# A change to a kernel

A Trainium2 kernel in raw Bass. Each change is traced through the code before it is run; then its result is given, and at the end why.

## The inputs

From the reference program:

~~~python
kernel_name = 'mk_xattn_ffn_d2_seqx_r4_a03c29'
~~~

The reference program's inputs, by name, type and shape:

~~~text
x: float32 [32, 128, 256]
ctx_1024: float32 [32, 128, 256]
mask_1x1xSxS2_ik1: int32 [1, 1, 128, 128]
L0_xattn_Wg: float32 [256, 8]
L0_xattn_bg: float32 [8]
L0_xattn_W1: float32 [8, 256, 1024]
L0_xattn_b1: float32 [8, 1024]
L0_xattn_W2: float32 [8, 1024, 256]
L0_xattn_b2: float32 [8, 256]
L0_ffn_wg: float32 [256, 8]
L0_ffn_w1: float32 [8, 256, 1024]
L0_ffn_b1: float32 [8, 1024]
L0_ffn_w2: float32 [8, 1024, 256]
L0_ffn_b2: float32 [8, 256]
L1_xattn_wq_w: float32 [256, 256]
L1_xattn_wq_b: float32 [256]
L1_xattn_wk_w: float32 [256, 256]
L1_xattn_wk_b: float32 [256]
L1_xattn_wv_w: float32 [256, 256]
L1_xattn_wv_b: float32 [256]
L1_xattn_wo_w: float32 [256, 256]
L1_xattn_wo_b: float32 [256]
L1_ffn_w_gate: float32 [768, 256]
L1_ffn_w_up: float32 [768, 256]
L1_ffn_w_down: float32 [256, 768]
~~~

## The kernel

This version passes the check below. Parts that the changes do not touch are left out, as marked.

~~~python
import concourse.bass as bass
from concourse import mybir
from contextlib import ExitStack, contextmanager
F32 = mybir.dt.float32
F16 = mybir.dt.float16
I32 = mybir.dt.int32
I16 = mybir.dt.int16
U16 = mybir.dt.uint16
ALU = mybir.AluOpType
ACT = mybir.ActivationFunctionType
AX_X = mybir.AxisListType.X
P = 128
WEIGHT_SCALE = 64.0
ROUND = 1.5 * 2.0**23
EPS = 1e-05
# ... lines 16 to 18 left out
    def sem(n):
        held.append(nc.alloc_semaphore(name=f"{name}_{n}"))
        return held[-1]
# ... lines 22 to 24 left out
class Order:
# ... lines 26 to 31 left out
    def tick(self, instruction):
        instruction.then_inc(self.semaphore, 1)
        self.count = self.count + 1
    def wait(self):
        self.engine.wait_ge(self.semaphore, self.count)
# ... lines 37 to 43 left out
def staggered(engine, count, *steps):
# ... lines 45 to 51 left out
    start, end = 1 + (behind + 1) // 2, (count - ahead) // 2
# ... lines 53 to 58 left out
def layernorm_scales(dve, order, x_all, stats, mean_var, var, rstd, rtmp, s_var, s_root):
    V = dve
    T = x_all.shape[1]
    for t in range(T):
        order.tick(V.bn_stats(stats[:, t, :], x_all[:, t, :]))
    order.wait()
    for t in range(T):
        order.tick(V.bn_aggr(mean_var[:, t, :], stats[:, t, :]))
    order.wait()
    V.tensor_scalar(var[:], mean_var[:, :, 1], EPS, None, ALU.add).then_inc(s_var, 1)
    dve.wait_ge(s_root, 1)
    order(V.reciprocal(rstd[:], rstd[:]))
    order(V.tensor_tensor(rtmp[:], rstd[:], rstd[:], ALU.mult))
    order(V.tensor_tensor(rtmp[:], rtmp[:], var[:], ALU.mult))
    order(V.tensor_scalar(rtmp[:], rtmp[:], -0.5, 1.5, ALU.mult, ALU.add))
    order(V.tensor_tensor(rstd[:], rstd[:], rtmp[:], ALU.mult))
def broadcast_rows(ap, rows, n):
    return bass.AP(tensor=ap.tensor, offset=ap.offset, ap=[[0, rows], [1, n]])
def experts(nc, name, x, gate_source, wg, bg, w1, b1, w2, b2, x_sum, normed, choices, capacity):
    tokens, D = x.shape
    E = wg.shape[1]
    F = w1.shape[2]
    T, DC, FC = tokens // P, D // P, F // P
# ... lines 82 to 93 left out
    with ExitStack() as ctx:
        sem = ctx.enter_context(stage_semaphores(nc, name))
        def sb(n, shape, dt):
            return ctx.enter_context(nc.sbuf_tensor(f"{name}_{n}", shape, dt))
# ... lines 98 to 102 left out
        x_all = sb("x_all", [P, T, D], F32)
# ... lines 104 to 134 left out
        before = sb("before", [P, P], F16)
# ... lines 136 to 143 left out
        shift = sb("shift", [P, T], F32)
        stats = sb("stats", [P, T, 6], F32)
        mean_var = sb("mean_var", [P, T, 2], F32)
        rstd = sb("rstd", [P, T], F32)
        rtmp = sb("rtmp", [P, T], F32)
# ... lines 149 to 155 left out
        first = sb("first", [P, T], F32)
# ... lines 157 to 179 left out
        s_var = sem("variances"); s_root = sem("roots"); s_normed = sem("normed"); s_scales = sem("norm_scales"); s_stored = sem("normed_stored"); s_begun = sem("x_sum_begun")
# ... lines 181 to 248 left out
        def _(pool):
# ... lines 250 to 276 left out
            def add(q, i, k):
# ... lines 278 to 312 left out
        def _(pe):
# ... lines 314 to 320 left out
            def gate_transposes(g):
# ... lines 322 to 325 left out
                for c in range(DC):
                    for k in range(GC):
                        mm = nc.tensor.transpose(h_ps[:, 2 * (g % 2) + c, k * P:(k + 1) * P],
                                                 gate_all[:, g * GC + k, c * P:(c + 1) * P], ident[:])
                mm.then_inc(s_tr, 1)
            def gate_logits(g):
# ... lines 332 to 334 left out
                for c in range(DC):
                    mm = nc.tensor.matmul(xT_ps[g % 2][0:E, :], wg_sb[:, c, :], gateT[g % 2][:, c, :], start=(c == 0), stop=(c == DC - 1))
                mm.then_inc(s_lg, 1)
            def logits_back(g):
                pe.wait_ge(s_lgc, g + 1)
                for k in range(GC):
                    t = g * GC + k
                    mm = nc.tensor.transpose(lg[:, t * E:(t + 1) * E], lgT[g % 2][:, k * P:(k + 1) * P], ident[0:E, 0:E])
# ... lines 343 to 356 left out
            for c in range(choices):
                pe.wait_ge(s_pick, c + 1)
                for t in range(T):
                    mm = nc.tensor.matmul(table, pick_lane[c][:, t, :], pick_tile[c][:, t, :], start=(c == 0 and t == 0),
# ... lines 361 to 435 left out
        def _(act):
# ... lines 437 to 449 left out
            for g in range(GROUPS):
# ... lines 451 to 453 left out
                if gate_source is None and g == 3:
                    act.wait_ge(s_var, 1)
                    nc.scalar.activation(rstd[:], rtmp[:], ACT.Sqrt).then_inc(s_root, 1)
            logits_copy(GROUPS - 1)
            def normalise(first_tile, end):
                for t in range(first_tile, end):
                    mm = nc.scalar.activation(x_all[:, t, :], x_all[:, t, :], ACT.Identity, bias=shift[:, t:t + 1], scale=rstd[:, t:t + 1])
                return mm
            if gate_source is not None:
                act.wait_ge(s_var, 1)
                nc.scalar.activation(rstd[:], rtmp[:], ACT.Sqrt).then_inc(s_root, 1)
# ... lines 465 to 470 left out
            if choices == 2:
                nc.scalar.activation(weight[1][:], rtmp[:], ACT.Exp).then_inc(s_exp, 1)
# ... lines 473 to 505 left out
        def split_lo(dve, e):
            for c in range(CPE):
                dve.wait_ge(s_hi, e * CPE + c + 1)
                nc.vector.scalar_tensor_tensor(w_lo[:, e, c, :], staged[c][:], WEIGHT_SCALE, w_hi[:, e, c, :],
                                               ALU.mult, ALU.subtract).then_inc(s_split, 1)
        @block.vector
        def _(dve):
# ... lines 513 to 518 left out
            order.wait()
            for t in range(T):
                order.tick(V.bn_aggr(mean_var[:, t, :], stats[:, t, :]))
            order.wait()
            V.tensor_scalar(rtmp[:], mean_var[:, :, 1], EPS, None, ALU.add).then_inc(s_var, 1)
            dve.wait_ge(s_root, 1)
# ... lines 525 to 529 left out
            if gate_source is not None:
                V.scalar_tensor_tensor(shift[:], mean_var[:, :, 0], -1.0, rstd[:], ALU.mult, ALU.mult).then_inc(s_scales, 1)
            else:
# ... lines 533 to 537 left out
                order.wait()
# ... lines 539 to 584 left out
            order.wait()
# ... lines 586 to 611 left out
            def softmax_of_two():
# ... lines 613 to 618 left out
                V.tensor_tensor(by_token[:], by_token[:], work, ALU.add).then_inc(s_wts, 1)
# ... lines 620 to 639 left out
            def x_low(q, i):
# ... lines 641 to 644 left out
                V.tensor_copy(weight_of_slot[:, bass.ds(2 * j, 2)], xg[i][:, :, bass.ds(e + D, 1)].rearrange("p k a -> p (k a)")).then_inc(s_wc[p], 1)
                V.tensor_tensor(xT_lo[p][:].rearrange("p c t -> p (c t)"), xT_ps[p][:],
                                xT_hi[p][:].rearrange("p c t -> p (c t)"), ALU.subtract).then_inc(s_xl[p], 1)
            def hidden_split(m, p):
                for b in range(4):
# ... lines 650 to 656 left out
                    V.tensor_tensor(lo, part, hi, ALU.subtract).then_inc(s_hl[p], 1)
            def result(m, p, i):
# ... lines 659 to 661 left out
                V.scalar_tensor_tensor(y[p], y_ps[p][:].rearrange("p (k d) -> p k d", k=2), 1 / WEIGHT_SCALE,
                                       b2_all[:, bass.ds(e, 1), :].to_broadcast([P, 2, D]), ALU.mult, ALU.add).then_inc(s_yb[p], 1)
# ... lines 664 to 685 left out
                hidden_split(m, p)
                result(m - 1 + p, 1 - p, j - 1)
            result(M - 1, 1, NT - 1)
def this(engine, semaphores, m, p):
# ... lines 690 to 696 stand in the diff
    H = 16
    DK = D // H
    HC = H // 2
    V1 = DK + 1
    QS = WEIGHT_SCALE * float(DK) ** 0.5
    assert D == 2 * P and DK == 16
    with ExitStack() as ctx:
        sem = ctx.enter_context(stage_semaphores(nc, name))
        def sb(n, shape, dt):
            return ctx.enter_context(nc.sbuf_tensor(f"{name}_{n}", shape, dt))
        def pb(n, shape, dt):
            return ctx.enter_context(nc.psum_tensor(f"{name}_{n}", shape, dt))
# ... lines 709 to 722 left out
        stats = sb("stats", [P, B, 6], F32)
        mean_var = sb("mean_var", [P, B, 2], F32)
        rstd = sb("rstd", [P, B], F32)
        var = sb("var", [P, B], F32)
        rtmp = sb("rtmp", [P, B], F32)
# ... lines 728 to 737 left out
        top = sb("top", [P, H], F32)
        prob = sb("prob", [P, H, P], F32)
        probT = sb("probT", [P, H, P], F32)
        rsum = sb("rsum", [P, H], F32)
# ... lines 742 to 747 stand in the diff
        oT_ps = pb("oT_ps", [P, 512], F32)
        s_x = [sem(f"x_quarter{q}_loaded") for q in range(4)]; s_c = two("context_loaded"); s_w = sem("weights_loaded")
        s_pool = sem("pool_order"); s_dve = sem("dve_order"); s_const = sem("constants")
        s_var = sem("variance"); s_root = sem("root"); s_prep = sem("dve_prepared")
        s_wt = two("weights_transposed"); s_wh = two("weights_hi"); s_wl = two("weights_lo")
# ... lines 753 to 758 left out
        s_s = [two(f"scores{r}") for r in range(2)]
        s_top = [two(f"top{r}") for r in range(2)]; s_mask = [two(f"masked{r}") for r in range(2)]
        s_sub = [two(f"shifted{r}") for r in range(2)]; s_exp = [two(f"exp{r}") for r in range(2)]
        s_pt = [two(f"prob_transposed{r}") for r in range(2)]; s_pT = [two(f"probT{r}_ready") for r in range(2)]
# ... lines 763 to 768 stand in the diff
        def slots(engine, slot, between=None):
            def run(group, i):
                def on(step, distance, *args):
                    j = i + distance
                    if isinstance(group, int) and not 0 <= 4 * group + j < B:
                        return
                    step(2 * group + j // 2, j % 2, j % 4, *args)
                slot(on)
            first, last_ = 1, B // 4 - 1
            for group in (-1, 0):
                for i in range(4):
                    run(group, i)
                    if between is not None:
                        between(4 * group + i)
            with engine.Fori(first, last_) as group:
                for i in range(4):
# ... lines 785 to 790 stand in the diff
            for i, w in enumerate((wq, wk, wv, wo)):
                sp.dma_start(w_rows[:, i], w.rearrange("(c p) d -> p c d", p=P)).then_inc(s_w, 16)
            for i, b in enumerate((bq, bk, bv, bo)):
                sp.dma_start(biases[:, i, :], broadcast_rows(b, P, D)).then_inc(s_w, 16)
            sp.dma_start(mask_sb[:], mask.rearrange("a b q k -> (a b q) k")).then_inc(s_w, 16)
            def load(m):
                for p in range(2):
                    free(sp, s_tp[p], m)
                    sp.dma_start(c_in[p][:], context[bass.ds((2 * m + p) * P, P), :]).then_inc(s_c[p], 16)
            load(0)
# ... lines 801 to 806 stand in the diff
        def _(pool):
            order = Order(pool, s_pool)
            order(nc.gpsimd.memset(ident[:], 0.0))
            order(nc.gpsimd.memset(ident16[:], 0.0))
# ... lines 811 to 816 left out
            pool.wait_ge(s_w, 16 * 9)
            def batch(m, p):
                b = 2 * m + p
                this(pool, s_xn, m, p)
                row = x_all[:, bass.ds(b, 1), :].rearrange("p a d -> p (a d)")
                nc.gpsimd.tensor_tensor(row, row, biases[:, 3, :], ALU.add).then_inc(s_xb[p], 1)
                this(pool, s_qh, m, p)
                q2 = q32[:].rearrange("p (h d) -> p h d", h=H).unsqueeze(2).to_broadcast([P, H, 2, DK])
                nc.gpsimd.tensor_tensor(q_parts[:, :, 2:4, :], q2, q_parts[:, :, 0:2, :], ALU.subtract).then_inc(s_ql[p], 1)
                this(pool, s_kh, m, p)
                k2 = k32[:].rearrange("p (h d) -> p h d", h=H).unsqueeze(2).to_broadcast([P, H, 2, DK])
                nc.gpsimd.tensor_tensor(k_parts[:, :, 1:4:2, :], k2, k_parts[:, :, 0:4:2, :], ALU.subtract).then_inc(s_kl[p], 1)
            def pair(m):
# ... lines 830 to 835 stand in the diff
            pe.wait_ge(s_w, 16 * 9)
            for i in range(4):
                p = i % 2
                if i >= 2:
                    pe.wait_ge(s_wl[p], i // 2)
                for r in range(DC):
                    for c in range(DC):
                        mm = nc.tensor.transpose(front[p][:, (c * DC + r) * P:(c * DC + r + 1) * P],
                                                 w_rows[:, i, r, c * P:(c + 1) * P], ident[:])
                mm.then_inc(s_wt[p], 1)
            pe.wait_ge(s_prep, 1)
            def front_in(m, p, i):
                this(pe, s_xn, m, p)
# ... lines 849 to 852 left out
                for c in range(DC):
                    mm = nc.tensor.transpose(front[0][:, (2 + c) * P:(3 + c) * P], c_in[p][:, c * P:(c + 1) * P], ident[:])
                mm.then_inc(s_tp[p], 1)
            def front_products(m, p, i):
                this(pe, s_tl, m, p)
                for c in range(DC):
# ... lines 859 to 862 left out
                    mm = nc.tensor.matmul(out, a_lo, wT_hi[:, 0, c, :], start=False, stop=(c == DC - 1))
                mm.then_inc(s_q[p], 1)
                last(pe, s_kT, m, p)
                for c in range(DC):
# ... lines 867 to 869 left out
                    mm = nc.tensor.matmul(front[1][:], a_lo, kvT_hi[:, c, :], start=False, stop=(c == DC - 1))
                mm.then_inc(s_kv[p], 1)
            def front_transposes(m, p, i):
                this(pe, s_ql, m, p)
                for c in range(HC):
                    mm = nc.tensor.transpose(front[0][:].bitcast(F16)[:, c * P:(c + 1) * P],
                                             q_parts[:, 2 * c:2 * c + 2].rearrange("p h k d -> p (h k d)"), ident16[:])
                mm.then_inc(s_qt[p], 1)
                this(pe, s_kl, m, p)
                this(pe, s_v32, m, p)
                for c in range(HC):
                    mm = nc.tensor.transpose(front[1][:].bitcast(F16)[:, c * P:(c + 1) * P],
                                             k_parts[:, 2 * c:2 * c + 2].rearrange("p h k d -> p (h k d)"), ident16[:])
                mm.then_inc(s_kt[p], 1)
            def scores(m, p, i, r):
# ... lines 885 to 889 left out
                for c in range(HC):
                    mm = nc.tensor.matmul(S[:, r, c, :], qT[p][rows, c, :], kT[p][rows, c, :], start=True, stop=True)
                mm.then_inc(s_s[r][p], 1)
            def prob_transposes(m, p, i, r):
                this(pe, s_exp[r], m, p)
                for c in range(HC):
                    mm = nc.tensor.transpose(S[:, r, c, :], prob[:, r * HC + c, :], ident[:])
                mm.then_inc(s_pt[r][p], 1)
            def value_products(m, p, i, r):
# ... lines 899 to 901 left out
                for c in range(HC):
                    h = r * HC + c
                    mm = nc.tensor.matmul(out_ps[:, h * V1:(h + 1) * V1], probT[:, h, :], v32[i][:, 2 * c + r, :],
                                          start=True, stop=True)
                if r == 1:
                    mm.then_inc(s_pv[p], 1)
            def out_transposes(m, p, i):
                this(pe, s_o, m, p)
                last(pe, s_done, m, p)
                for c in range(DC):
                    mm = nc.tensor.transpose(oT_ps[:, c * P:(c + 1) * P], o32[:, c * P:(c + 1) * P], ident[:])
                mm.then_inc(s_ot[p], 1)
            def out_product(m, p, i):
                this(pe, s_ol, m, p)
                for c in range(DC):
# ... lines 917 to 919 left out
                    mm = nc.tensor.matmul(out, oT_lo[:, c, :], wT_hi[:, 3, c, :], start=False, stop=(c == DC - 1))
                mm.then_inc(s_out[p], 1)
# ... lines 922 to 935 left out
        def _(act):
            A = nc.scalar
            for i in range(4):
                p = i % 2
                act.wait_ge(s_wt[p], i // 2 + 1)
                A.activation(wT_hi[:, i].rearrange("p c d -> p (c d)"), front[p][:], ACT.Copy, scale=WEIGHT_SCALE).then_inc(s_wh[p], 1)
            def root(tiles):
                A.activation(rstd[:, tiles], var[:, tiles], ACT.Sqrt).then_inc(s_root, 1)
            act.wait_ge(s_var, 1)
            root(slice(0, QB))
            def between(n):
                if n == 2:
                    act.wait_ge(s_var, 2)
                    root(slice(QB, B))
            def front_in(m, p, i):
                this(act, s_tp, m, p)
                A.activation(inT_hi[:].rearrange("p c t -> p (c t)"), front[0][:], ACT.Copy).then_inc(s_th[p], 1)
            def front_high(m, p, i):
                this(act, s_q32, m, p)
                q2 = q32[:].rearrange("p (h d) -> p h d", h=H).unsqueeze(2).to_broadcast([P, H, 2, DK])
                A.activation(q_parts[:, :, 0:2, :], q2, ACT.Copy).then_inc(s_qh[p], 1)
                this(act, s_k32, m, p)
                k2 = k32[:].rearrange("p (h d) -> p h d", h=H).unsqueeze(2).to_broadcast([P, H, 2, DK])
                A.activation(k_parts[:, :, 0:4:2, :], k2, ACT.Copy).then_inc(s_kh[p], 1)
            def query_copy(m, p, i):
                this(act, s_qt, m, p)
                A.activation(qT[p][:].rearrange("p c t -> p (c t)"), front[0][:].bitcast(F16), ACT.Copy).then_inc(s_qT[p], 1)
            def key_copy(m, p, i):
                this(act, s_kt, m, p)
                A.activation(kT[p][:].rearrange("p c t -> p (c t)"), front[1][:].bitcast(F16), ACT.Copy).then_inc(s_kT[p], 1)
            def exps(m, p, i, r):
                this(act, s_sub[r], m, p)
                part = prob[:, r * HC:(r + 1) * HC, :]
                A.activation(part, part, ACT.Exp).then_inc(s_exp[r][p], 1)
            def prob_copy(m, p, i, r):
                this(act, s_pt[r], m, p)
                A.activation(probT[:, r * HC:(r + 1) * HC, :], S[:, r], ACT.Copy).then_inc(s_pT[r][p], 1)
            def out_high(m, p, i):
                this(act, s_ot, m, p)
                A.activation(oT_hi[:].rearrange("p c t -> p (c t)"), oT_ps[:, 0:D], ACT.Copy).then_inc(s_oh[p], 1)
# ... lines 976 to 987 left out
        def _(dve):
            V = nc.vector
            order = Order(dve, s_dve)
            dve.wait_ge(s_w, 16 * 9)
            for i in range(4):
                p = i % 2
                dve.wait_ge(s_wh[p], i // 2 + 1)
                V.scalar_tensor_tensor(wT_lo[:, i].rearrange("p c d -> p (c d)"), front[p][:], WEIGHT_SCALE,
                                       wT_hi[:, i].rearrange("p c d -> p (c d)"), ALU.mult, ALU.subtract).then_inc(s_wl[p], 1)
# ... lines 997 to 1008 left out
            def variances(tiles):
                order.wait()
                for t in range(tiles.start, tiles.stop):
                    order.tick(V.bn_aggr(mean_var[:, t, :], stats[:, t, :]))
                order.wait()
                V.tensor_scalar(var[:, tiles], mean_var[:, tiles, 1], EPS, None, ALU.add).then_inc(s_var, 1)
            def scales(tiles, n):
                dve.wait_ge(s_root, n)
                r, w = rstd[:, tiles], rtmp[:, tiles]
                order(V.reciprocal(r, r))
                order(V.tensor_tensor(w, r, r, ALU.mult))
                order(V.tensor_tensor(w, w, var[:, tiles], ALU.mult))
                order(V.tensor_scalar(w, w, -0.5, 1.5, ALU.mult, ALU.add))
# ... lines 1022 to 1026 left out
            def between(n):
                if -1 <= n <= 1:
                    statistics(n + 2)
                if n == 2:
# ... lines 1031 to 1036 stand in the diff
                V.tensor_scalar(xn[:], x_all[:, bass.ds(b, 1), :].rearrange("p a d -> p (a d)"),
                                mean_var[:, bass.ds(b, 1), 0], rstd[:, bass.ds(b, 1)], ALU.subtract, ALU.mult).then_inc(s_xn[p], 1)
            def front_low(m, p, i):
                this(dve, s_th, m, p)
                V.tensor_tensor(inT_lo[:].rearrange("p c t -> p (c t)"), front[0][:],
                                inT_hi[:].rearrange("p c t -> p (c t)"), ALU.subtract).then_inc(s_tl[p], 1)
            def front_bias(m, p, i):
                this(dve, s_q, m, p)
                last(dve, s_kl, m, p)
                last(dve, s_ql, m, p)
                V.scalar_tensor_tensor(q32[:], front[0][:, 0:D], 1 / QS, biases[:, 0, :], ALU.mult, ALU.add).then_inc(s_q32[p], 1)
                this(dve, s_kv, m, p)
                V.scalar_tensor_tensor(k32[:], front[1][:, 0:D], 1 / WEIGHT_SCALE, biases[:, 1, :], ALU.mult, ALU.add).then_inc(s_k32[p], 1)
            def value_bias(m, p, i):
# ... lines 1051 to 1056 stand in the diff
                dve.sem_inc(s_go)
                V.copy_predicated(S[:, r], masked[:].unsqueeze(1).to_broadcast(wide),
                                  tiny[:].unsqueeze(1).to_broadcast(wide)).then_inc(s_mask[r][p], 1)
                this(dve, s_mask[r], m, p)
                V.tensor_reduce(top[:, r * HC:(r + 1) * HC], S[:, r], AX_X, ALU.max).then_inc(s_top[r][p], 1)
            def softmax_shift(m, p, i, r):
                this(dve, s_top[r], m, p)
                last(dve, s_pt[r], m, p)
                V.tensor_tensor(prob[:, r * HC:(r + 1) * HC, :], S[:, r],
                                top[:, r * HC:(r + 1) * HC].unsqueeze(2).to_broadcast(wide), ALU.subtract).then_inc(s_sub[r][p], 1)
            def divide(m, p, i):
                this(dve, s_pv, m, p)
                o = out_ps[:, 0:H * V1].rearrange("p (r c v) -> p r c v", r=2, v=V1)
                V.reciprocal(rsum[:].rearrange("p (r c) -> p r c", r=2), o[:, :, :, DK]).then_inc(s_rs[p], 1)
                this(dve, s_rs, m, p)
                last(dve, s_ot, m, p)
                V.tensor_tensor(o32[:].rearrange("p (c r d) -> p r c d", r=2, d=DK), o[:, :, :, 0:DK],
                                rsum[:].rearrange("p (r c) -> p r c", r=2).unsqueeze(3).to_broadcast([P, 2, HC, DK]),
                                ALU.mult).then_inc(s_o[p], 1)
            def out_low(m, p, i):
                this(dve, s_oh, m, p)
                V.tensor_tensor(oT_lo[:].rearrange("p c t -> p (c t)"), oT_ps[:, 0:D],
                                oT_hi[:].rearrange("p c t -> p (c t)"), ALU.subtract).then_inc(s_ol[p], 1)
            def finish(m, p, i):
                b = 2 * m + p
                this(dve, s_out, m, p)
                this(dve, s_xb, m, p)
                row = x_all[:, bass.ds(b, 1), :].rearrange("p a d -> p (a d)")
                V.scalar_tensor_tensor(row, oT_ps[:, D:2 * D], 1 / WEIGHT_SCALE, row, ALU.mult, ALU.add).then_inc(s_done[p], 1)
            def slot(on):
                on(front_low, 1)
                on(normalise, 2)
                on(softmax_top, 0, 0)
                on(front_bias, 1)
                on(softmax_shift, 0, 0)
                on(out_low, -2)
                on(value_bias, 1)
                on(softmax_top, 0, 1)
# ... lines 1095 to 1116 stand in the diff
    CW = 2048
    WIDE = COLS // CW
    NP = TG * IC
    BANKS = 4
# ... lines 1121 to 1123 left out
    SIG_TOP = 65535.0 / 65536.0
    with ExitStack() as ctx:
        sem = ctx.enter_context(stage_semaphores(nc, name))
        def sb(n, shape, dt):
# ... lines 1128 to 1134 stand in the diff
        y_all = flat[:, y_at:COLS].rearrange("p (t d) -> p t d", d=D)
        yT = sb("yT", [P, 2, DC, tokens], F16)
        yT_hi, yT_lo = yT[:, 0], yT[:, 1]
        guT_hi = sb("guT_hi", [P, 2, DC, I], F16)
        guT_lo = sb("guT_lo", [P, 2, DC, I], F16)
        dT_hi = sb("dT_hi", [P, IC, D], F16)
# ... lines 1141 to 1147 stand in the diff
        rtmp = sb("rtmp", [P, T], F32)
        NB = W // BLOCK
        b_scale = sb("b_scale", [P, NB], F32)
        b_inv = sb("b_inv", [P, NB], F32)
        maxes = sb("maxes", [P, 2, NP], F32)
        step_max = sb("step_max", [P, T], F32)
        largest = sb("largest", [P, 5], F32)
        reduced = sb("reduced", [P, 5], F32)
        scale = sb("scale", [P, 5], F32)
# ... lines 1157 to 1162 left out
        w_in = [flat[:, 0:W], u_all[:].rearrange("p b n -> p (b n)")[:, 0:W], work[:, 2:4].rearrange("p a c -> p (a c)")[:, 0:W]]
# ... lines 1164 to 1166 left out
        wide = [work[:, 2 * p:2 * p + 2, :].rearrange("p a c -> p (a c)") for p in range(2)]
        later = yT[:].rearrange("p h c t -> p (h c t)").bitcast(F32).rearrange("p (n c) -> p n c", c=CW)
        LB = 4
        parts = [[yT[:, h, p, 0:GW // 2].rearrange("p (c t) -> p c t", c=IC) for p in range(2)] for h in range(2)]
# ... lines 1171 to 1177 stand in the diff
        s_pr = sem("product_in_bank"); s_ev = sem("bank_copied"); s_um = sem("up_max_taken")
        s_us = [sem(f"up{i}_stored") for i in range(UB)]
        s_g = {k: sem("gate_" + k) for k in ("rounded", "sigmoid", "sig", "product", "max")}
        s_later = [sem(f"later{i}_loaded") for i in range(LB)]
# ... lines 1182 to 1185 left out
        BIG_X, BIG_GATE, BIG_UP, BIG_GATED, BIG_O = range(5)
        def weight_group(i, j):
            if i < 2:
                return [w_in[i][:, c * D + d * P:c * D + d * P + P] for c in (2 * j, 2 * j + 1) for d in range(DC)]
            return [w_in[i][:, r * I + c * P:r * I + c * P + P] for c in (2 * j, 2 * j + 1) for r in range(DC)]
# ... lines 1191 to 1194 left out
        WG = IC // 2
# ... lines 1196 to 1200 left out
            return flat[:, i * CW:(i + 1) * CW]
        def pair_of_tiles(q):
            g, h = divmod(q, 2)
            return flat[:, g * GW:(g + 1) * GW].rearrange("p (c t) -> p c t", c=IC)[:, :, h * 2 * P:(h + 1) * 2 * P]
# ... lines 1205 to 1212 stand in the diff
                sp.dma_start(up_raw[:, n * N:(n + 1) * N], u_out[n % UB]).then_inc(s_us[n % UB], 16)
            for b in range(UB):
                sp.wait_ge(s_us[b], 16 * (NP // UB))
            sp.wait_ge(s_pr, 2 * NP)
            for i in range(WIDE):
                free(sp, s_o["product"], i - LB + 1)
                sp.dma_start(later[:, i % LB, :], up_raw[:, i * CW:(i + 1) * CW]).then_inc(s_later[i % LB], 16)
# ... lines 1220 to 1226 left out
        def _(pool):
# ... lines 1228 to 1231 left out
            nc.gpsimd.memset(round_c[:], ROUND).then_inc(s_const, 1)
            for n, col in enumerate((BIG_X, BIG_GATE, BIG_UP, BIG_GATED, BIG_O)):
                pool.wait_ge(s_big, n + 1)
                nc.gpsimd.partition_all_reduce(reduced[:, col:col + 1], largest[:, col:col + 1], P,
                                               bass.bass_isa.ReduceOp.max).then_inc(s_red, 1)
        @block.tensor
        def _(pe):
# ... lines 1239 to 1246 stand in the diff
                    mm = nc.tensor.transpose(ps[n % 2][:, k * P:(k + 1) * P], part, ident[:])
                mm.then_inc(s_wt, 1)
            def tokens_in(q):
                pe.wait_ge(s_t, q + 1)
                if q >= 2:
                    pe.wait_ge(s_ql, q - 1)
                for t in range(2):
                    for c in range(DC):
                        mm = nc.tensor.transpose(ps[2 + q % 2][:, (2 * c + t) * P:(2 * c + t + 1) * P],
                                                 rounded[q % 2][:, t * D + c * P:t * D + (c + 1) * P], ident[:])
                mm.then_inc(s_qt, 1)
            def product(i, g, c0):
# ... lines 1259 to 1263 left out
                for c in range(DC):
# ... lines 1265 to 1267 left out
                    mm = nc.tensor.matmul(bank, lo, y_at_g[0][:, c], start=False, stop=(c == DC - 1))
                mm.then_inc(s_pr, 1)
# ... lines 1270 to 1273 left out
            pe.wait_ge(s_wl, WG)
# ... lines 1275 to 1282 left out
            pe.wait_ge(s_wl, 3 * WG)
# ... lines 1284 to 1286 left out
            for q in range(PAIRS):
# ... lines 1288 to 1291 left out
                for t in range(2):
                    bank = ps[q % 2][:, t * D:(t + 1) * D]
                    rows_t = slice(t * P, (t + 1) * P)
                    for c in range(IC):
                        nc.tensor.matmul(bank, hi[:, c, rows_t], dT_hi[:, c, :], start=(c == 0 and t == 0), stop=False, skip_group_check=True)
                        nc.tensor.matmul(bank, hi[:, c, rows_t], dT_lo[:, c, :], start=False, stop=False, skip_group_check=True)
                        mm = nc.tensor.matmul(bank, lo[:, c, rows_t], dT_hi[:, c, :], start=False, stop=(c == IC - 1), skip_group_check=True)
                mm.then_inc(s_d["product"], 1)
        @block.scalar
        def _(act):
            A = nc.scalar
            act.wait_ge(s_var, 1)
            A.activation(rstd[:], var[:], ACT.Sqrt).then_inc(s_root, 1)
            act.wait_ge(s_const, 2)
            def weights_hi(i, j):
# ... lines 1307 to 1309 left out
                A.activation(weight_parts(i, j, guT_hi, dT_hi), bank, ACT.Copy, scale=WEIGHT_SCALE).then_inc(s_wh, 1)
            def round_tokens(q):
                if q >= 2:
                    act.wait_ge(s_qt, q - 1)
                A.activation(rounded[q % 2][:, 0:2 * D], flat[:, y_at + q * 2 * D:y_at + (q + 1) * 2 * D], ACT.Identity,
                             bias=round_c[:], scale=to_int[:, 0:1]).then_inc(s_t, 1)
            def tokens_hi(q):
                act.wait_ge(s_qt, q + 1)
                A.activation(yT_hi[:, :, q * 2 * P:(q + 1) * 2 * P],
                             low16(ps[2 + q % 2][:]).rearrange("p (c t) -> p c t", c=DC), ACT.Copy).then_inc(s_qh, 1)
            def evict_gate(g, c0):
                n = g * IC + c0
                act.wait_ge(s_pr, n + 1)
                A.activation(gate_at(g, c0), ps[4 + n % BANKS][:], ACT.Copy).then_inc(s_ev, 1)
            def evict_up(n):
                act.wait_ge(s_pr, NP + n + 1)
                if n >= UB:
                    act.wait_ge(s_us[n % UB], 16 * (n // UB))
                    act.wait_ge(s_um, n - UB + 1)
# ... lines 1329 to 1334 stand in the diff
            for q in range(2):
                tokens_hi(q)
            for g in range(TG):
# ... lines 1338 to 1349 left out
                if g >= 2:
                    weights_hi(1 + (g - 2) // WG, (g - 2) % WG)
            def round_gate(i):
                A.activation(step(i), step(i), ACT.Identity, bias=round_c[:], scale=to_int[:, 1:2]).then_inc(s_g["rounded"], 1)
            def sigmoid(i):
# ... lines 1355 to 1357 left out
                A.activation(sig[i % SB], low16(step(i)), ACT.Sigmoid, scale=scale[:, 1:2]).then_inc(s_g["sigmoid"], 1)
# ... lines 1359 to 1366 left out
            def round_up(i):
                act.wait_ge(s_later[i % LB], 16 * (i // LB + 1))
                A.activation(later[:, i % LB, :], later[:, i % LB, :], ACT.Identity, bias=round_c[:],
                             scale=to_int[:, 2:3]).then_inc(s_o["up_rounded"], 1)
            def round_gated(i):
                A.activation(wide_step(i), wide_step(i), ACT.Identity, bias=round_c[:], scale=to_int[:, 3:4]).then_inc(s_o["rounded"], 1)
# ... lines 1373 to 1379 left out
            def round_product(q):
                if q >= 2:
                    act.wait_ge(s_d["lo"], q - 1)
                A.activation(wide[q % 2][:, 0:GW // 2].rearrange("p (c t) -> p c t", c=IC), pair_of_tiles(q),
                             ACT.Identity, bias=round_c[:], scale=to_int[:, 4:5]).then_inc(s_d["rounded"], 1)
            def product_hi(q):
# ... lines 1386 to 1388 left out
                A.activation(parts[0][q % 2].rearrange("p c t -> p (c t)"), low16(wide[q % 2][:, 0:GW // 2]), ACT.Copy).then_inc(s_d["hi"], 1)
# ... lines 1390 to 1393 left out
                    round_product(q + 1)
                product_hi(q)
        @block.vector
# ... lines 1397 to 1409 stand in the diff
                    dve.wait_ge(s_w[i], 16)
                    order(V.tensor_reduce(b_scale[:], blocks, AX_X, ALU.max, apply_absolute_value=True))
                    order(V.tensor_scalar(b_scale[:], b_scale[:], 1 / WQMAX, 1e-12, ALU.mult, ALU.max))
                    order(V.reciprocal(b_inv[:], b_scale[:]))
                if k == 1:
                    order(V.tensor_tensor(blocks, blocks, b_inv[:].unsqueeze(2).to_broadcast([P, NB, BLOCK]), ALU.mult))
                if k == 2:
# ... lines 1417 to 1423 stand in the diff
                bank = ps[n % 2][:].rearrange("p (c r q) -> p c r q", c=2, r=DC)
                for c in range(2):
                    ins = V.scalar_tensor_tensor(weight_parts(i, j, guT_lo, dT_lo)[:, c], bank[:, c], WEIGHT_SCALE,
                                                 weight_parts(i, j, guT_hi, dT_hi)[:, c], ALU.mult, ALU.subtract)
                ins.then_inc(s_wl, 1)
            def new_scale(c, unit):
                big = reduced[:, c:c + 1]
                if unit is not None:
                    order(V.tensor_scalar(tmp[:, c:c + 1], big, unit, None, ALU.mult))
                    big = tmp[:, c:c + 1]
                order(V.tensor_scalar(scale[:, c:c + 1], big, 1 / QMAX, 1e-12, ALU.mult, ALU.max))
                order(V.reciprocal(to_int[:, c:c + 1], scale[:, c:c + 1]))
                if unit is not None:
                    order(V.tensor_scalar(to_int[:, c:c + 1], to_int[:, c:c + 1], unit, None, ALU.mult))
            def tokens_lo(q):
# ... lines 1439 to 1451 stand in the diff
            for g in range(TG):
                for c0 in range(IC):
                    n = g * IC + c0
                    dve.wait_ge(s_ev, n + 1)
                    order.tick(V.tensor_reduce(maxes[:, 0, n:n + 1], gate_at(g, c0), AX_X, ALU.max, apply_absolute_value=True))
                    if g + 1 < TG and c0 in (1, 3):
                        tokens_lo(2 * g + 2 + c0 // 2)
                if g < 4:
                    for k in (2 * g, 2 * g + 1):
                        dequantise(1 + k // 4, k % 4)
                if g >= 2:
                    weights_lo(1 + (g - 2) // WG, (g - 2) % WG)
            order.wait()
            V.tensor_reduce(largest[:, BIG_GATE:BIG_GATE + 1], maxes[:, 0, :], AX_X, ALU.max).then_inc(s_big, 1)
# ... lines 1466 to 1468 left out
            order(V.tensor_scalar(unit[:, 1:2], scale[:, 1:2], 2.0**-16, None, ALU.mult))
            def sigmoid_integers(i):
                dve.wait_ge(s_g["sigmoid"], i + 1)
                V.tensor_scalar(sig[i % SB], sig[i % SB], SIG_TOP, SIG_ROUND, ALU.min, ALU.add).then_inc(s_g["sig"], 1)
# ... lines 1473 to 1476 left out
            def gated_max(i):
                dve.wait_ge(s_g["product"], i + 1)
                V.tensor_reduce(step_max[:, i:i + 1], step(i), AX_X, ALU.max, apply_absolute_value=True).then_inc(s_g["max"], 1)
            for i in range(STEPS):
# ... lines 1481 to 1484 left out
                for n in (2 * i, 2 * i + 1):
                    dve.wait_ge(s_ev, NP + n + 1)
                    V.tensor_reduce(maxes[:, 1, n:n + 1], u_out[n % UB], AX_X, ALU.max, apply_absolute_value=True).then_inc(s_um, 1)
            dve.wait_ge(s_um, NP)
            V.tensor_reduce(largest[:, BIG_UP:BIG_UP + 1], maxes[:, 1, :], AX_X, ALU.max).then_inc(s_big, 1)
# ... lines 1490 to 1494 left out
            V.tensor_reduce(largest[:, BIG_GATED:BIG_GATED + 1], step_max[:, 0:STEPS], AX_X, ALU.max).then_inc(s_big, 1)
# ... lines 1496 to 1509 left out
            order.wait()
            V.tensor_reduce(largest[:, BIG_O:BIG_O + 1], step_max[:, 0:WIDE], AX_X, ALU.max).then_inc(s_big, 1)
# ... lines 1512 to 1515 left out
            def product_lo(q):
                dve.wait_ge(s_d["hi"], q + 1)
                V.tensor_tensor(parts[1][q % 2].rearrange("p c t -> p (c t)"), low16(wide[q % 2][:, 0:GW // 2]),
                                parts[0][q % 2].rearrange("p c t -> p (c t)"), ALU.subtract).then_inc(s_d["lo"], 1)
            def add_to_x(q):
# ... lines 1521 to 1523 left out
                V.scalar_tensor_tensor(u_out[q % 2], ps[q % 2][:], tmp[:, 4:5],
                                       x_all[:, 2 * q:2 * q + 2, :].rearrange("p a d -> p (a d)"), ALU.mult, ALU.add).then_inc(s_d["out"], 1)
# ... lines 1526 to 1530 left out
def two_layers(nc, x, context, mask, e2, e1, attn, ffn, out):
    tokens, D = x.shape
    E = e1["wg"].shape[1]
    I = ffn["w_gate"].shape[0]
    x_sum = nc.dram_tensor("x_sum", (tokens + P, D), F32, kind="Internal").ap()
    normed = nc.dram_tensor("normed", (tokens + P, D + E), F32, kind="Internal").ap()
    up_raw = nc.dram_tensor("up_raw", (P, I // P * tokens), F32, kind="Internal").ap()
# ... lines 1538 to 1546 stand in the diff
         "L1_xattn_wq_w", "L1_xattn_wq_b", "L1_xattn_wk_w", "L1_xattn_wk_b",
         "L1_xattn_wv_w", "L1_xattn_wv_b", "L1_xattn_wo_w", "L1_xattn_wo_b",
         "L1_ffn_w_gate", "L1_ffn_w_up", "L1_ffn_w_down"]
def kernel(**inputs):
# ... lines 1551 to 1555 left out
    for name in NAMES:
        array = np.ascontiguousarray(inputs[name])
        arrays[f"in_{name}"] = array
        a[name] = nc.dram_tensor(f"in_{name}", array.shape, mybir.dt.from_np(array.dtype), kind="ExternalInput").ap()
    shape = inputs["x"].shape
    out = nc.dram_tensor("out", shape, F32, kind="ExternalOutput").ap()
# ... lines 1562 to 1571 left out
~~~

## The check

Each version is built for the chip and then run in the instruction-level simulator with its race detector on. The run must end, and the outputs must be finite and agree with the reference within bounds. A version can fail by a data race, a semaphore race, a deadlock, NaN or inf, wrong values, a read of memory that it has not written, or a refusal by the build. The simulator fills memory that was never written with NaN and refuses most reads of bytes that still belong to an earlier tile. The race detector takes semaphore waits and drains, with what follows from them, as order. Queue order serves between TensorE's matmuls and transposes, except in the row-tile case below; on another engine it does not order a compute instruction's write after an earlier compute instruction's read, whatever the distance. It also counts as data races, when nothing orders them, two engines on one PSUM bank and 32-partition quadrant, reads included; two matmuls from different row tiles of one tiling mode into one bank and quadrant; and two Pool instructions in which different Q7 cores both read or both write the same 16 partitions, the cores being counted from each operand's start partition. A wait on an engine's compute instruction covers its earlier compute instructions. Most reads of SBUF or PSUM bytes last written under another tensor's name are refused, padding included.

## Change 1, to the kernel above

~~~diff
--- before.py
+++ after.py
@@ -690,7 +690,9 @@
     engine.wait_ge(semaphores[p], m + 1)
 def last(engine, semaphores, m, p):
     free(engine, semaphores[1 - p], m + p)
-def attention(nc, name, x_all, x_sum, context, mask, wq, bq, wk, bk, wv, bv, wo, bo):
+BLOCK = 32
+WQMAX = 7.0
+def attention(nc, name, x_all, out_stats, gate_rows, w_gate, x_sum, context, mask, wq, bq, wk, bk, wv, bv, wo, bo):
     B = x_all.shape[1]
     D = x_all.shape[2]
     DC = D // P
@@ -742,6 +744,10 @@
         o32 = sb("o32", [P, D], F32)
         oT_hi = sb("oT_hi", [P, DC, P], F16)
         oT_lo = sb("oT_lo", [P, DC, P], F16)
+        NB = gate_rows.shape[1] // BLOCK
+        gate_blocks = gate_rows.rearrange("p (b k) -> p b k", k=BLOCK)
+        g_scale = sb("g_scale", [P, NB], F32)
+        g_inv = sb("g_inv", [P, NB], F32)
         S = pb("S", [P, 2, HC, P], F32)
         front = [pb(f"front{i}", [P, 512], F32) for i in range(2)]
         out_ps = pb("out_ps", [P, 512], F32)
@@ -763,6 +769,7 @@
         s_pv = two("pv_product"); s_rs = two("rsum_ready"); s_o = two("o32_ready")
         s_ot = two("o_transposed"); s_oh = two("oT_hi_ready"); s_ol = two("oT_lo_ready")
         s_out = two("out_product"); s_done = two("batch_done")
+        s_gate = sem("gate_rows_loaded"); s_gscale = sem("gate_scales_ready"); s_gq = sem("gate_weights_quantised")
         s_go = sem("dve_goes_on")
         M = B // 2
         QB = B // 4
@@ -785,6 +792,8 @@
                     run(group, i)
             for i in range(8):
                 run(last_, i)
+                if between is not None:
+                    between(4 * last_ + i)
         block = ctx.enter_context(nc.Block())
         @block.sync
         def _(sp):
@@ -801,6 +810,7 @@
             x_tiles = x_sum.rearrange("(t p) d -> p t d", p=P)
             for q in range(4):
                 sp.dma_start(x_all[:, q * QB:(q + 1) * QB, :], x_tiles[:, q * QB:(q + 1) * QB, :]).then_inc(s_x[q], 16)
+            sp.dma_start(gate_rows.rearrange("p (c d) -> p c d", d=D), w_gate.rearrange("(c p) d -> p c d", p=P)).then_inc(s_gate, 16)
             with sp.Fori(1, M) as m:
                 load(m)
         @block.gpsimd
@@ -830,6 +840,13 @@
                 for p in range(2):
                     batch(m, p)
             each(pool, M, pair)
+            pool.wait_ge(s_gscale, 1)
+            nc.gpsimd.tensor_tensor(gate_blocks, gate_blocks, g_inv[:].unsqueeze(2).to_broadcast([P, NB, BLOCK]), ALU.mult).then_inc(s_gq, 1)
+            pool.wait_ge(s_gq, 1)
+            nc.gpsimd.tensor_scalar(gate_blocks, gate_blocks, ROUND, -ROUND, ALU.add, ALU.add).then_inc(s_gq, 1)
+            pool.wait_ge(s_gq, 2)
+            nc.gpsimd.tensor_tensor(gate_blocks, gate_blocks, g_scale[:].unsqueeze(2).to_broadcast([P, NB, BLOCK]), ALU.mult).then_inc(s_gq, 1)
+            pool.wait_ge(s_gq, 3)
         @block.tensor
         def _(pe):
             pe.wait_ge(s_const, 7)
@@ -1031,6 +1048,11 @@
                     variances(slice(QB, B))
                 if n == 3:
                     scales(slice(QB, B), 2)
+                if n == 4 * (B // 4 - 1):
+                    dve.wait_ge(s_gate, 16)
+                    order(V.tensor_reduce(g_scale[:], gate_blocks, AX_X, ALU.max, apply_absolute_value=True))
+                    order(V.tensor_scalar(g_scale[:], g_scale[:], 1 / WQMAX, 1e-12, ALU.mult, ALU.max))
+                    V.reciprocal(g_inv[:], g_scale[:]).then_inc(s_gscale, 1)
             def normalise(m, p, i):
                 b = 2 * m + p
                 last(dve, s_tp, m, p)
@@ -1051,6 +1073,11 @@
                 this(dve, s_kv, m, p)
                 V.scalar_tensor_tensor(v32[i][:, :, 0:DK], front[1][:, D:2 * D].rearrange("p (h d) -> p h d", h=H), 1 / WEIGHT_SCALE,
                                        biases[:, 2, :].rearrange("p (h d) -> p h d", h=H), ALU.mult, ALU.add).then_inc(s_v32[p], 1)
+            def row_statistics(m, p, i):
+                this(dve, s_done, m, p)
+                b = 2 * m + p
+                V.bn_stats(out_stats[:, bass.ds(b, 1), :].rearrange("p a d -> p (a d)"),
+                           x_all[:, bass.ds(b, 1), :].rearrange("p a d -> p (a d)"))
             wide = [P, HC, P]
             def softmax_top(m, p, i, r):
                 this(dve, s_s[r], m, p)
@@ -1095,22 +1122,22 @@
                 on(finish, -2)
                 on(softmax_shift, 0, 1)
                 on(divide, -1)
+                on(row_statistics, -3)
             slots(dve, slot, between)
             for p in range(2):
                 dve.wait_ge(s_done[p], M)
 def low16(ap):
     return ap.bitcast(I16).rearrange("p (n two) -> p n two", two=2)[:, :, 0]
-def gated_ffn(nc, name, x_all, w_gate, w_up, w_down, up_raw, out):
+def gated_ffn(nc, name, x_all, stats, act_all, I, w_up, w_down, up_raw, out):
     T, D = x_all.shape[1], x_all.shape[2]
     tokens = T * P
-    I = w_gate.shape[0]
     DC, IC = D // P, I // P
-    BLOCK = 32
-    WQMAX = 7.0
     QMAX = 2.0**15 - 1
     N = 512
     TG = tokens // N
     GW = IC * N
+    ON_ACT = 22
+    MAX_AT = (7, 15, ON_ACT - 1)
     COLS = TG * GW
     CB = 1024
     STEPS = COLS // CB
@@ -1128,7 +1155,6 @@
             return ctx.enter_context(nc.sbuf_tensor(f"{name}_{n}", shape, dt))
         def pb(n, shape, dt):
             return ctx.enter_context(nc.psum_tensor(f"{name}_{n}", shape, dt))
-        act_all = sb("act_all", [P, COLS], F32)
         flat = act_all[:]
         W = IC * D
         y_at = COLS - T * D
@@ -1141,7 +1167,7 @@
         dT_lo = sb("dT_lo", [P, IC, D], F16)
         ident = sb("ident", [P, P], F32)
         round_c = sb("round_c", [P, 1], F32)
-        stats = sb("stats", [P, T, 6], F32)
+        shift = sb("shift", [P, T], F32)
         mean_var = sb("mean_var", [P, T, 2], F32)
         rstd = sb("rstd", [P, T], F32)
         var = sb("var", [P, T], F32)
@@ -1171,7 +1197,7 @@
         ps = [pb(f"ps{i}", [P, N], F32) for i in range(8)]
         s_w = [sem(f"rows{i}_loaded") for i in range(3)]
         s_const = sem("constants"); s_pool = sem("pool_order"); s_dve = sem("dve_order")
-        s_var = sem("variance"); s_root = sem("root")
+        s_var = sem("variance"); s_root = sem("root"); s_shift = sem("norm_scales"); s_norm = sem("tiles_normalised")
         s_deq = sem("weights_dequantised"); s_wt = sem("weights_transposed"); s_wh = sem("weights_hi"); s_wl = sem("weights_lo")
         s_big = sem("largest_ready"); s_red = sem("largest_reduced"); s_scale = sem("scales_ready")
         s_t = sem("x_rounded"); s_qt = sem("x_transposed"); s_qh = sem("yT_hi_ready"); s_ql = sem("yT_lo_ready")
@@ -1205,8 +1231,7 @@
         block = ctx.enter_context(nc.Block())
         @block.sync
         def _(sp):
-            for i, w in enumerate((w_gate, w_up)):
-                sp.dma_start(w_in[i].rearrange("p (c d) -> p c d", d=D), w.rearrange("(c p) d -> p c d", p=P)).then_inc(s_w[i], 16)
+            sp.dma_start(w_in[1].rearrange("p (c d) -> p c d", d=D), w_up.rearrange("(c p) d -> p c d", p=P)).then_inc(s_w[1], 16)
             sp.dma_start(w_in[2].rearrange("p (c i) -> p c i", i=I), w_down.rearrange("(c p) i -> p c i", p=P)).then_inc(s_w[2], 16)
             for n in range(NP):
                 sp.wait_ge(s_ev, NP + n + 1)
@@ -1239,8 +1264,8 @@
             pe.wait_ge(s_const, 2)
             def weights(i, j):
                 n = i * WG + j
-                if j == 0:
-                    pe.wait_ge(s_deq, i + 1)
+                if i > 0 and j == 0:
+                    pe.wait_ge(s_deq, i)
                 if n >= 2:
                     pe.wait_ge(s_wl, n - 1)
                 for k, part in enumerate(weight_group(i, j)):
@@ -1329,6 +1354,11 @@
                 A.activation(u_out[n % UB], ps[4 + (NP + n) % BANKS][:], ACT.Copy).then_inc(s_ev, 1)
             for j in range(WG):
                 weights_hi(0, j)
+            act.wait_ge(s_shift, 1)
+            for t in range(ON_ACT):
+                mm = A.activation(y_all[:, t, :], x_all[:, t, :], ACT.Identity, bias=shift[:, t:t + 1], scale=rstd[:, t:t + 1])
+                if t in MAX_AT:
+                    mm.then_inc(s_norm, 1)
             act.wait_ge(s_scale, 1)
             for q in range(2):
                 round_tokens(q)
@@ -1397,13 +1427,17 @@
         def _(dve):
             V = nc.vector
             order = Order(dve, s_dve)
-            layernorm_scales(dve, order, x_all, stats, mean_var, var, rstd, rtmp, s_var, s_root)
             for t in range(T):
-                order.tick(V.tensor_scalar(y_all[:, t, :], x_all[:, t, :], mean_var[:, t, 0:1], rstd[:, t:t + 1],
-                                           ALU.subtract, ALU.mult))
+                order.tick(V.bn_aggr(mean_var[:, t, :], stats[:, t, :]))
             order.wait()
-            order(V.tensor_reduce(step_max[:, 0:T], y_all, AX_X, ALU.max, apply_absolute_value=True))
-            V.tensor_reduce(largest[:, BIG_X:BIG_X + 1], step_max[:, 0:T], AX_X, ALU.max).then_inc(s_big, 1)
+            V.tensor_scalar(var[:], mean_var[:, :, 1], EPS, None, ALU.add).then_inc(s_var, 1)
+            dve.wait_ge(s_root, 1)
+            order(V.reciprocal(rstd[:], rstd[:]))
+            order(V.tensor_tensor(rtmp[:], rstd[:], rstd[:], ALU.mult))
+            order(V.tensor_tensor(rtmp[:], rtmp[:], var[:], ALU.mult))
+            order(V.tensor_scalar(rtmp[:], rtmp[:], -0.5, 1.5, ALU.mult, ALU.add))
+            order(V.tensor_tensor(rstd[:], rstd[:], rtmp[:], ALU.mult))
+            V.scalar_tensor_tensor(shift[:], mean_var[:, :, 0], -1.0, rstd[:], ALU.mult, ALU.mult).then_inc(s_shift, 1)
             def dequantise(i, k):
                 blocks = w_in[i].rearrange("p (b k) -> p b k", k=BLOCK)
                 if k == 0:
@@ -1417,7 +1451,7 @@
                     order(V.tensor_scalar(blocks, blocks, ROUND, -ROUND, ALU.add, ALU.add))
                 if k == 3:
                     V.tensor_tensor(blocks, blocks, b_scale[:].unsqueeze(2).to_broadcast([P, NB, BLOCK]), ALU.mult).then_inc(s_deq, 1)
-                    dve.wait_ge(s_deq, i + 1)
+                    dve.wait_ge(s_deq, i)
             def weights_lo(i, j):
                 n = i * WG + j
                 dve.wait_ge(s_wh, n + 1)
@@ -1439,13 +1473,23 @@
                 dve.wait_ge(s_qh, q + 1)
                 V.tensor_tensor(yT_lo[:, :, q * 2 * P:(q + 1) * 2 * P], low16(ps[2 + q % 2][:]).rearrange("p (c t) -> p c t", c=DC),
                                 yT_hi[:, :, q * 2 * P:(q + 1) * 2 * P], ALU.subtract).then_inc(s_ql, 1)
-            for k in range(4):
-                dequantise(0, k)
+            def largest_of(first, end):
+                order.tick(V.tensor_reduce(step_max[:, first:end], y_all[:, first:end, :], AX_X, ALU.max, apply_absolute_value=True))
+            for j in range(WG):
+                weights_lo(0, j)
+            for t in range(ON_ACT, T):
+                order.tick(V.tensor_scalar(y_all[:, t, :], x_all[:, t, :], mean_var[:, t, 0:1], rstd[:, t:t + 1],
+                                           ALU.subtract, ALU.mult))
+            order.wait()
+            largest_of(ON_ACT, T)
+            for n, end in enumerate(MAX_AT):
+                dve.wait_ge(s_norm, n + 1)
+                largest_of(MAX_AT[n - 1] + 1 if n else 0, end + 1)
+            order.wait()
+            V.tensor_reduce(largest[:, BIG_X:BIG_X + 1], step_max[:, 0:T], AX_X, ALU.max).then_inc(s_big, 1)
             dve.wait_ge(s_red, 1)
             new_scale(0, None)
             V.nop().then_inc(s_scale, 1)
-            for j in range(WG):
-                weights_lo(0, j)
             for q in range(2):
                 tokens_lo(q)
             order(V.tensor_scalar(unit[:, 0:1], scale[:, 0:1], 1 / WEIGHT_SCALE, None, ALU.mult))
@@ -1538,9 +1582,11 @@
     experts(nc, "top2", x, context, e2["wg"], e2["bg"], e2["w1"], e2["b1"], e2["w2"], e2["b2"], x_sum, normed, 2, None)
     experts(nc, "top1", x_sum[0:tokens], None, e1["wg"], None, e1["w1"], e1["b1"], e1["w2"], e1["b2"], x_sum, normed, 1,
             tokens // E)
-    with nc.sbuf_tensor("x_held", [P, tokens // P, D], F32) as x_held:
-        attention(nc, "attn", x_held, x_sum[0:tokens], context, mask, **attn)
-        gated_ffn(nc, "ffn", x_held, ffn["w_gate"], ffn["w_up"], ffn["w_down"], up_raw, out)
+    with nc.sbuf_tensor("x_held", [P, tokens // P, D], F32) as x_held, \
+            nc.sbuf_tensor("stats_held", [P, tokens // P, 6], F32) as stats_held, \
+            nc.sbuf_tensor("ffn_act_all", [P, I // P * tokens], F32) as act_all:
+        attention(nc, "attn", x_held, stats_held, act_all[:, 0:I // P * D], ffn["w_gate"], x_sum[0:tokens], context, mask, **attn)
+        gated_ffn(nc, "ffn", x_held, stats_held, act_all, I, ffn["w_up"], ffn["w_down"], up_raw, out)
 NAMES = ["x", "ctx_1024", "mask_1x1xSxS2_ik1",
          "L0_xattn_Wg", "L0_xattn_bg", "L0_xattn_W1", "L0_xattn_b1", "L0_xattn_W2", "L0_xattn_b2",
          "L0_ffn_wg", "L0_ffn_w1", "L0_ffn_b1", "L0_ffn_w2", "L0_ffn_b2",
~~~

### Trace

**Step 1, the diff in order.**
- `BLOCK`, `WQMAX` become module names. `attention` gains `out_stats, gate_rows, w_gate`.
- New `g_scale`, `g_inv`, the view `gate_blocks`, and `s_gate`, `s_gscale`, `s_gq`.
- `slots` calls `between(4 * last_ + i)` in the tail.
- SP loads gate rows. Pool gets three operations after its loop.
- DVE `between` gets a branch that makes the gate scales. `row_statistics` runs at distance -3.
- `gated_ffn` takes `stats`, `act_all`, `I`. It drops its own `act_all`, `stats` and gate load, and adds `shift`, `s_shift`, `s_norm`.
- `s_deq` is renumbered. Tiles 0..21 are normalised on ACT. `weights_lo(0, j)` moves earlier.
- `two_layers` holds `x_held`, `stats_held`, `ffn_act_all` over both stages.

**Step 2, shapes.** `later` splits yT into 2048-wide rows with LB = 4: yT has 2*2*tokens f16 = 2*tokens floats = 8192, so tokens = 4096 and T = B = 32, TG = 8. The schedule `1 + (g - 2) // WG` for g = 2..7 must cover i = 1, 2, so WG = 3, IC = 6, I = 768. Then W = 1536, NB = 48, COLS = 24576. The new tensor is `I // P * tokens` = 24576 wide, equal to COLS. `gate_rows` is 1536 wide, split by the DMA as 6 x 256, which matches w_gate's 768 rows.

**Step 3, space.** During attention the held tensors take 32 KiB + 96 KiB + 768 B. The printed attention tensors are prob and probT at 8 KiB each and smaller ones; with the omitted ones, about 70 KiB more is plausible against roughly 208 KiB usable. The sum cannot be formed exactly. In the FFN, `act_all` and `stats` only move and growth is `shift`, 128 B.

**Step 4, does row_statistics reach every row?** In group 0, i = 3 gives j = 0, row 0. In the loop, group 1, i = 0 gives j = -3, so m = 2 - 2 = 0, p = 1, row 1; group 6, i = 3 gives row 24. In the tail with last_ = 7, i = 0 gives row 25, i = 6 gives row 31, and i = 7 gives 32, rejected by the `< B` test. All 32 rows of stats_held are written, once each.

**Step 5, is its read of x_all ordered?** `finish` of row b runs one slot earlier and increments `s_done[p]`. `this(dve, s_done, m, p)` waits for m + 1. For row 1 that is s_done[1] >= 1, already issued. For row 31 it is s_done[1] >= 16, from the finish in slot i = 5. Pool's bias add to that row precedes finish through `s_xb`. Nobody writes the row later.

**Step 6, does bn_stats of row 31 finish before `bn_aggr`?** It carries no increment, and the last DVE waits are on `s_done`, which precedes it. One order left is the end of `nc.Block()`. An all-engine barrier is described as a drain and wait on every engine, and the detector takes drains as order. The exit code is not printed. If it drains, the edge exists; this remains the thinnest point of the change.

**Step 7, does the extra `between` repeat anything?** Tail values are 28..35. ACT's hook acts only at n == 2. DVE's older branches act at -1..3. The new one acts at 4 * 7 = 28, once. `order` is used statically before the Fori and here after it, never within the printed loop steps, so the Python count agrees with the semaphore.

**Step 8, gate chain.** SP issues the load before its `load(m)` loop; DVE waits `s_gate` for 16. Each scale step goes through `order(...)`, then `V.reciprocal(...)` increments `s_gscale`. Pool's wait at 1 covers the earlier reduce's read of gate_blocks and the write of g_scale. Pool then multiplies, waits 1, rounds, waits 2, multiplies, waits 3. Every operand is fp32 in SBUF from partition 0, so Pool's ban on PSUM does not bite and each Q7 core keeps its own partitions. Could it deadlock? Pool finishes all batches before waiting, and DVE needs no `s_gq`. The arithmetic matches the old DVE form: scale, add and subtract ROUND, scale.

**Step 9, gate rows in the FFN.** `w_in[0] = flat[:, 0:W]` is the same named tensor, so no foreign name arises. PE no longer waits `s_deq` for i = 0; Pool's own wait on `s_gq` 3 lies before the block end. `s_deq` gets 1 from i = 1 and 2 from i = 2; both `pe.wait_ge(s_deq, i)` and `dve.wait_ge(s_deq, i)` ask 1 and 2. A hidden wait for 3 would hang, but the lines are unseen and none printed has it.

**Step 10, FFN opening, hand run.** DVE: aggregates, variance, wait `s_root`. ACT: Sqrt first, then `weights_hi(0, 0..2)`. PE's n = 2 transpose needs `s_wl` >= 1, which DVE gives after computing `shift`; that needed only `s_root`. No cycle. ACT then waits `s_shift`, whose instruction covers the rstd write. DVE performs all three `weights_lo` before its tiles, each behind `s_wh`, so the ps[0] and ps[1] accesses stay in PE, ACT, DVE turns.

**Step 11, the normalised tiles.** ACT writes tiles 0..21 and increments at 7, 15, 21. DVE waits 1, 2, 3 and reduces 0:8, 8:16, 16:22; a wait covers ACT's earlier instructions. DVE writes 22..31, waits, reduces 22:32. All 32 columns of step_max exist before `BIG_X`. Does y_all overlap live gate rows? y_at = 24576 - 8192 = 16384, above 1536. ACT's `round_tokens` follows `s_scale`, after DVE's `s_norm` waits and tile waits, so both halves are visible.

**Step 12, later overwrites and values.** `evict_gate` overwrites the gate rows only after `s_pr`, and those products follow the transposes on PE. The ACT form x * rstd - mean * rstd differs from the DVE form by fp32 rounding, far below the 16-bit quantisation step. [P,1] scale and bias operands are legal for ACTIVATE.

**Step 13, forecast.** No printed line shows a missing edge, unwritten byte or unmet wait. The riskiest new access is `bn_aggr` reading stats_held row 31; the block boundary's drain and barrier close it, with `this(dve, s_done, m, p)` closing its source. The remaining doubt is that boundary and the unseen FFN space and `s_deq` lines. A pass is expected.

Verdict before the run: it passes the check (chance of passing: 82 in 100).

### Result

The version passed the check. It also gave the right result on a Trainium2 chip.

## Why change 1 passed

A near version deadlocked:

~~~text
DeadlockException: Deadlock detected!
simulate(): machine quiescent with 21 timeline(s) still parked — deadlock:
  core 0 I-19243: parked on SemWait { wait: SyncWait { sync_type: semaphore, id: 122, ant_name: Some("ffn_bank_copied"), wait_mode: sem_ge_imm, wait_value: Some(49), wait_reg: None }, receive_overhead_ns: 0 }
  core 0 I-19408: parked on SemWait { wait: SyncWait { sync_type: semaphore, id: 114, ant_name: Some("ffn_largest_ready"), wait_mode: sem_ge_imm, wait_value: Some(2), wait_reg: None }, receive_overhead_ns: 35 }
[cut]
~~~

From that version to this one:

~~~diff
--- before.py
+++ after.py
@@ -1452,5 +1452,5 @@
                 if k == 3:
                     V.tensor_tensor(blocks, blocks, b_scale[:].unsqueeze(2).to_broadcast([P, NB, BLOCK]), ALU.mult).then_inc(s_deq, 1)
-                    dve.wait_ge(s_deq, i + 1)
+                    dve.wait_ge(s_deq, i)
             def weights_lo(i, j):
                 n = i * WG + j
~~~

The easiest place to break was the renumbering of `s_deq`. The change removes `dequantise(0, k)`, so gate rows no longer increment that semaphore. Its value is 1 after `dequantise(1, 3)` and 2 after `dequantise(2, 3)`. The DVE now waits `dve.wait_ge(s_deq, i)`, and PE waits `pe.wait_ge(s_deq, i)` only when `i > 0`. Each wait asks for 1, then 2, and both values arrive.

The near version kept `dve.wait_ge(s_deq, i + 1)`. In the gate loop at g = 1, `dequantise(1, 3)` brings `s_deq` to 1 and DVE then waits for 2. The only further increment is DVE's own later `dequantise(2, 3)`, so it never comes.

The printed lines of the message show the consequences. Pool's loop wait for `ffn_largest_ready` at 2 is for `BIG_GATE`, which DVE writes after the gate loop. The wait for `ffn_bank_copied` at 49 is SP's `sp.wait_ge(s_ev, NP + n + 1)` with NP = 48 and n = 0. The DVE wait itself is not in the printed part, but the one differing line pins it. The rule comes from the code: a wait's value must be reachable from increments that do not stand behind it.

The trace in hindsight. Step 9 decided it: it counted `s_deq` as 1 and 2 and matched both waits to them. Step 2's inferred IC = 6 and TG = 8 give NP = 48, which agrees with the message's 49 = 48 + 1. Steps 3, 6 and 9 rested on code that is not printed: the space sum, the block exit and a possible hidden `s_deq` wait. The pass settles that the space fits, that the last `bn_stats` is ordered before `bn_aggr` for the checker, and that no wait for 3 is left.

To carry over. When a change removes one producer from a counted semaphore, recount every wait on it, including the producing engine's wait on its own increment.
